# A change to a kernel

A Trainium2 kernel in raw Bass. Each change is traced through the code before it is run; then its result is given, and at the end why.

## The kernel

This version passes the check below. Parts that the changes do not touch are left out, as marked.

~~~python
from contextlib import ExitStack
import numpy as np
import concourse.bass as bass
from concourse import mybir
F32 = mybir.dt.float32
F16 = mybir.dt.float16
BF16 = mybir.dt.bfloat16
ALU = mybir.AluOpType
ACT = mybir.ActivationFunctionType
AX_X = mybir.AxisListType.X
RMAX = bass.bass_isa.ReduceOp.max
P = 128
D = 256
C = D // P
H = 16
HD = D // H
PAIRS = H // 2
T = 12544 // P
# ... lines 19 to 22 left out
VW = 32
HID = 1024
HC = HID // P
RING = 4
X_SCALE = 16.0
W_SCALE = 32.0
S_SCALE = 16.0
LN_EPS = 1e-5
RMS_EPS = 1e-6
ROUND = 12582912.0
NEG = -1e30
M_SCALE = 256.0
# ... lines 35 to 51 stand in the diff
def halves_swapped(ap):
    return ap.rearrange("p (h u e) -> p h u e", u=2, e=8)[:, :, ::-1, :]
# ... lines 54 to 57 left out
def perceiver_block(nc, A, out):
    with ExitStack() as ctx:
        def sb(name, shape, dt=F32):
            return ctx.enter_context(nc.sbuf_tensor(name, shape, dt))
        def ps(name, shape, dt=F32):
            return ctx.enter_context(nc.psum_tensor(name, shape, dt))
        def sem(name):
            return ctx.enter_context(nc.semaphore(name))
# ... lines 66 to 80 left out
        vt = sb("vt", [P, RING, H, VW])
# ... lines 82 to 86 left out
        cols = sb("cols", [P, 2 * C + HC])
        rows = sb("rows", [P, 7, D])
        idf = sb("idf", [P, P])
        idh = sb("idh", [P, P], F16)
        idb = sb("idb", [P, P], BF16)
        masks = sb("masks", [P, 2 + 8 + P])
        hmask = masks[:, 0:2]
        hmask8 = masks[:, 2:10]
        causal = masks[:, 10:10 + P]
        mhalf = sb("mhalf", [P, 1])
        ones = sb("ones", [P, P])
        crow = sb("crow", [P, 3 * D])
        ck = sb("ck", [P, D])
        xs = sb("xs", [P, D])
        res = sb("res", [P, D])
        st = sb("st", [P, 6])
        smv = sb("smv", [P, 2])
        sva = sb("sva", [P, 1])
        srs = sb("srs", [P, 1])
        tT = sb("tT", [P, C, P])
        qr = sb("qr", [P, D])
        norms = sb("norms", [P, 3 * H])
        roots = sb("roots", [P, 3 * H])
        kbnd = sb("kbnd", [P, H])
        bnd = sb("bnd", [P, H])
        bmx = sb("bmx", [P, 2])
        nbias = sb("nbias", [P, 1])
        flag = sb("flag", [P, 1], mybir.dt.int32)
# ... lines 115 to 126 stand in the diff
        alpha1 = sb("alpha1", [P, HC])
        flat = ctx_sb[:, :, :].rearrange("p t c -> p (t c)")
        used = [0]
        def late(n):
            used[0] += n
            assert used[0] <= T * D
            return flat[:, used[0] - n:used[0]]
        wog = late(4 * D).rearrange("p (w c n) -> p w c n", w=2, c=C)
# ... lines 135 to 157 stand in the diff
        betab = late(C * P).rearrange("p (c n) -> p c n", c=C)
        sq = late(C * D).rearrange("p (c n) -> p c n", c=C)
        xq, qb, qc, qs, csq, qsq = [late(D) for _ in range(6)]
        qp = late(3 * P).bitcast(F16).rearrange("p (a w n) -> p a w n", a=PAIRS, w=3)
# ... lines 162 to 168 left out
        g_max, g_run, g_one = late(H), late(H), late(2)
        g_row = late(P // 2).bitcast(F16)
        psS = [ps(f"psS{i}", [P, 8 * P]) for i in range(2)]
        psO = ps("psO", [P, 4 * P])
# ... lines 173 to 181 stand in the diff
        stats_s, mv_s, va_s, rs_s = [sem(n) for n in ("stats_s", "mv_s", "va_s", "rs_s")]
        xn_s, xhi_s, xlo_s, xt_ps, xt_sb = [sem(n) for n in ("xn_s", "xhi_s", "xlo_s", "xt_ps", "xt_sb")]
        kv_ps, kb_s, v_s, kc_s, ks_s, kr_s = [sem(n) for n in ("kv_ps", "kb_s", "v_s", "kc_s", "ks_s", "kr_s")]
        khi_s, klo_s, kt_ps, kt_sb = [sem(n) for n in ("khi_s", "klo_s", "kt_ps", "kt_sb")]
        sc_ps = [sem(f"sc_ps{i}") for i in range(2)]
# ... lines 187 to 194 stand in the diff
        GDVE = "st pad mv va xn hi lo xT kb kc ks kr khi khi2 klo khat mx0 mx1 run".split()
        GPE = "xT kv kT sc".split()
# ... lines 197 to 220 left out
        def _(sp):
            cv = A["ctx"].rearrange("(t p) c -> p t c", p=P)
# ... lines 223 to 244 left out
            AHEAD = 5
            FULL = T // RING
# ... lines 247 to 249 left out
            def group_tables(i):
                for k in range(RING):
                    tables(i * RING + k, k)
            with sp.Fori(1, AHEAD + 1) as i:
                tokens(i)
            sp.wait_ge(dve_s, dve("qhat"))
            for k in range(1, RING):
                sp.dma_start(qhat[0:96, k, :], qhat[0:96, 0, :]).then_inc(qh_in, 16)
            sp.wait_ge(dve_s, dve("flag"))
            with sp.If(sp.value_load(flag[0:1, 0:1]) > 0):
                exact_maximum()
            with sp.Fori(1, FULL - AHEAD) as i:
                tokens(i + AHEAD)
# ... lines 263 to 277 stand in the diff
        @block.gpsimd
        def _(g):
            g.memset(mhalf[:], -0.5)
            g.memset(vt[:].rearrange("p r h n -> p (r h n)"), 0.0).then_inc(pool_s, 1)
# ... lines 282 to 290 stand in the diff
                    rsqrt("x2_rs", "x2_va")
                if t == -4:
                    g.wait_ge(dve_s, dve("qb"))
                    g.wait_ge(rope0_in, 16)
                    g.tensor_tensor(qs.rearrange("p (h u e) -> p h u e", u=2, e=8), halves_swapped(qb),
                                    over_heads(rope[:, 0:1, HD:2 * HD]).rearrange("p h (u e) -> p h u e", u=2),
                                    ALU.mult).then_inc(pool_s, 1)
# ... lines 298 to 319 left out
            def exact_maximum():
                g.wait_ge(dve_s, dve("flag"))
                with g.If(g.value_load(flag[0:1, 0:1]) > 0):
                    with g.Fori(0, T) as t:
                        g.wait_ge(gdve_s, gdve(t, "va"))
# ... lines 325 to 332 stand in the diff
            a.dma_start(xs[:], A["x"][0]).then_inc(x_in, 16)
            a.dma_start(cols[:], A["cols"]).then_inc(cols_in, 16)
            a.dma_start(wkvq[:, :, 0:2 * D], A["wkvT"].rearrange("(c p) n -> p c n", p=P)).then_inc(wkv_in, 16)
            a.dma_start(wkvq[:, :, 2 * D:3 * D], A["wqT"].rearrange("(c p) n -> p c n", p=P)).then_inc(wq_in, 16)
            a.dma_start(idf[:], A["idf"]).then_inc(id_in, 16)
            a.dma_start(idh[:], A["idh"]).then_inc(id_in, 16)
            a.dma_start(masks[:], A["masks"]).then_inc(masks_in, 16)
            a.dma_start(khat[MROW:MROW + 1].rearrange("p r n -> p (r n)"), A["mk"]).then_inc(mrow_in, 16)
            a.dma_start(qhat[MROW:MROW + 1].rearrange("p r n -> p (r n)"), A["mq"]).then_inc(mrow_in, 16)
# ... lines 342 to 358 left out
            def slot(t, k, group):
# ... lines 360 to 374 left out
                if live(t + 2):
# ... lines 376 to 381 left out
                    a.activation(vt[:, r, :, 0:HD], psKV[:, D:2 * D].rearrange("p (h e) -> p h e", h=H), ACT.Copy,
                                 scale=1.0 / (X_SCALE * W_SCALE)).then_inc(v_s, 1)
                if live(t):
                    exps(t, k, 1)
            def exps(t, k, s):
# ... lines 387 to 389 left out
                if begun(t - 2):
                    a.wait_ge(pv_s[s], t - 1)
# ... lines 392 to 415 stand in the diff
                return te.matmul(o, l, r, start=start, stop=stop, **kw)
            def turn(name, dst, src, ident):
                for c in range(C):
                    ins = te.transpose(dst[:, c * P:(c + 1) * P], src[:, c * P:(c + 1) * P], ident)
                ins.then_inc(pe_s, 1)
# ... lines 421 to 431 left out
            def before(t):
                if t == -3:
# ... lines 434 to 437 left out
                    te.wait_ge(act_s, act("wsq"))
# ... lines 439 to 441 left out
                if t == -1:
                    te.wait_ge(dve_s, dve("qlo"))
                    for p in range(PAIRS):
                        ins = te.transpose(psO[:, :].bitcast(F16)[0:96, p * P:(p + 1) * P], qp[:, p].rearrange("p w n -> p (w n)"), idh[:])
# ... lines 446 to 451 stand in the diff
                    with te.Fori(0, T) as t:
                        te.wait_ge(gdve_s, gdve(t, "lo"))
                        for j in range(4):
                            ins = te.transpose(psO[:, :].bitcast(F16)[:, j * P:(j + 1) * P], g_split[:, j // 2, (j % 2) * P:(j % 2 + 1) * P], idh[:])
# ... lines 456 to 534 left out
            def product(name, o, lT, w, l_ready):
                te.wait_ge(dve_s, dve(l_ready))
                for c in range(C):
                    ins = mm(o, lT[:, c, :], w[:, c, :], c == 0, c == C - 1)
                ins.then_inc(pe_s, 1)
            def heads_back(name, src_ready):
                te.wait_ge(dve_s, dve(src_ready))
# ... lines 542 to 618 stand in the diff
        def _(v):
            def tt(o, x, y, op):
                return v.tensor_tensor(o, x, y, op)
            def ts(o, x, s1, s2, op0, op1=ALU.bypass):
                if s2 is None:
                    return v.tensor_scalar(o, x, s1, None, op0)
                return v.tensor_scalar(o, x, s1, s2, op0, op1)
            def magnitude(o, x):
                return v.scalar_tensor_tensor(out=o, in0=x, scalar=-1.0, in1=x, op0=ALU.mult, op1=ALU.max)
# ... lines 628 to 642 left out
            def before(t):
# ... lines 644 to 687 left out
                if t == -1:
# ... lines 689 to 694 left out
                    v.scalar_tensor_tensor(out=kbnd[:], in0=roots[:, H:2 * H], scalar=D ** 0.5 / W_SCALE, in1=roots[:, 2 * H:3 * H],
                                           op0=ALU.mult, op1=ALU.add).then_inc(dve_s, 1)
                    v.wait_ge(dve_s, dve("kbnd"))
                    tt(bnd[:], kbnd[:], roots[:, 0:H], ALU.mult).then_inc(dve_s, 1)
                    v.wait_ge(dve_s, dve("bnd"))
                    v.tensor_reduce(bmx[:, 0:1], bnd[:], AX_X, ALU.max).then_inc(dve_s, 1)
                if t == 0:
                    v.wait_ge(pool_s, pool("bmax"))
                    ts(nbias[:], bmx[:, 1:2], -HD ** -0.5, -1.0, ALU.mult, ALU.add).then_inc(dve_s, 1)
                    ts(flag[:], bmx[:, 1:2], SAFE * HD ** 0.5, None, ALU.is_gt).then_inc(dve_s, 1)
# ... lines 705 to 710 stand in the diff
                v.memset(g_q[MROW:MROW + 1, :], 0.0)
                v.tensor_copy(g_q[0:MROW, :], qhat[0:MROW, 0, :])
# ... lines 713 to 760 left out
            def slot(t, k, group):
# ... lines 762 to 800 left out
                if live(t + 2):
# ... lines 802 to 811 left out
                    v.tensor_tensor(kr[:, b, :], kc[:, b, :], ks[:, b, :], ALU.add).then_inc(kr_s, 1)
            slots(v, slot, before)
            def weighted(tag_r, tag_a, dst):
                o4 = psS[0][:, 0:4 * P].rearrange("p (h n) -> p h n", h=H)
                v.reciprocal(rden[:], o4[:, :, HD]).then_inc(dve_s, 1)
                v.wait_ge(dve_s, dve(tag_r))
                tt(dst.rearrange("p (h e) -> p h e", h=H), o4[:, :, 0:HD],
                             rden[:].unsqueeze(2).to_broadcast([P, H, HD]), ALU.mult).then_inc(dve_s, 1)
# ... lines 820 to 978 stand in the diff
    dist = np.abs(pos[None, :] - pos[:, None])
    bias = (np.exp(-dist * f(0.1)) - dist * f(0.05)).astype(f)
    at = ((np.arange(T * P, dtype=f) + f(0.5)) * f(P / (T * P)) - f(0.5)).astype(f)
# ... lines 982 to 1003 left out
def kernel(**inputs):
    import concourse.bacc as bacc
    from concourse.bass_utils import run_bass_kernel_spmd
    I = {n: np.asarray(v) for n, v in inputs.items()}
    x3 = lambda n: I["L0_" + n]
# ... lines 1009 to 1015 left out
    arrays = {
# ... lines 1017 to 1021 left out
        "mq": np.zeros((1, RING * H * P), np.float16),
        "wog": np.stack([chunks(x3("xattn_Wout")), chunks(x3("xattn_Wgate"))], axis=1),
# ... lines 1024 to 1029 stand in the diff
        "idh": np.eye(P, dtype=np.float16),
        "masks": masks,
# ... lines 1032 to 1037 left out
    A = {n: nc.dram_tensor(f"in_{n}", v.shape, mybir.dt.from_np(v.dtype), kind="ExternalInput").ap() for n, v in arrays.items()}
# ... lines 1039 to 1042 left out
~~~

## The check

Each version is built for the chip and then run in the instruction-level simulator with its race detector on. The run must end, and the outputs must be finite and agree with the reference within bounds. A version can fail by a data race, a semaphore race, a deadlock, NaN or inf, wrong values, a read of memory that it has not written, or a refusal by the build. The simulator fills memory that was never written with NaN and refuses most reads of bytes that still belong to an earlier tile. The race detector takes semaphore waits and drains, with what follows from them, as order. Queue order serves between TensorE's matmuls and transposes, except in the row-tile case below; on another engine it does not order a compute instruction's write after an earlier compute instruction's read, whatever the distance. It also counts as data races, when nothing orders them, two engines on one PSUM bank and 32-partition quadrant, reads included; two matmuls from different row tiles of one tiling mode into one bank and quadrant; and two Pool instructions in which different Q7 cores both read or both write the same 16 partitions, the cores being counted from each operand's start partition. A wait on an engine's compute instruction covers its earlier compute instructions. Most reads of SBUF or PSUM bytes last written under another tensor's name are refused, padding included.

## Change 1, to the kernel above

~~~diff
--- before.py
+++ after.py
@@ -35,17 +35,18 @@
 SAFE = 36.0
 def steps(names):
     names = names.split()
+    assert len(names) == len(set(names))
     return lambda name: names.index(name) + 1
 DVE_STEPS = """ones x_st x_mv x_va res x2_st x2_mv x2_va betab wgkv wgq xq kvlo ck qb qc qr qlo nw nc nq
     qhat kbnd bnd bmax nbias flag
-    osb idb rden att attc attT ae aeT z e1 gate dd dg x1 l1_st l1_mv l1_va h
-    wab wabs ws ws2 wr wt0 wt1 wtern ab1 ab2 alpha1 alpha2
-    rva hn rn mx mxc rsc sc cod0 cod1 cod codT tw q3 qkT0 qbd0 qkT1 qbd1 vv0 vv
-    sm smx smd pT osb2 rden2 y yva yn yrn ymx ymxc yrsc ysc ycod0 ycod1 ycod ycodT ytw yo x2
-    l2_st l2_mv l2_va l2 l2T oa ob out"""
-ACT_STEPS = "kvhi wsq xqT crow csq qhi qsq roots ez sg1 sg2 hsq ex ysq ge"
-PE_STEPS = """crow xqT q bnd qT oT attT ae aeT z wsum alpha1 alpha2
-    codT q3 qkT0 qkT1 sc pT o2 oT2 ycodT yo l2T hid out"""
+    idb cmask wab0 wab1 al10 ws ws2 wt0 wt1 wtern al11 alpha1 al2 osb dg0 dg1 alpha2
+    rden att attc attT ae aeT dd xr z dg x1 l1_st l1_mv l1_va h hv rva u mx mxc rr sc cq ck3 cv codq codk codv tw0 tw
+    codkT q2lo klo kT qbT mx0 sub0 mx1 sub1 mx2 sub2 mx3 sub3 pT3 rden2 y yu ymx yva ymxc yrr ysc yc ycod ycodT ytw0 ytw x2
+    l2_st l2_mv l2_va l2 x2b l2lo l2T oa out"""
+ACT_STEPS = """kvhi wsq xqT crow csq qhi qsq roots sg1 sg2 sigt gate expt
+    codqT codvT q2hi khi vv qaT ex0 ex1 pT0 ex2 pT1 ex3 pT2 ysq gelt l2hi"""
+PE_STEPS = """crow xqT q bnd qT wsum alpha2 oT attT ae aeT z
+    codqT codkT q3 k3 codvT v3 qaT qbT kT sc0 sc1 sc2 sc3 pT0 pT1 pT2 pT3 o2 ycodT yo l2T out"""
 POOL_STEPS = "vt0 vt x_rs x2_rs qs bmax l1_rs h_rs y_rs l2_rs"
 PRODS = ((0, 0), (0, 1), (1, 0), (1, 1), (2, 0), (3, 0))
 FIRST, LOOP0, LOOP1, LAST = -6, 4, 92, T + 1
@@ -115,12 +116,17 @@
         rden = sb("rden", [P, H])
         junk = sb("junk", [P, D])
         sqs = sb("sqs", [P, 1])
+        rms = sb("rms", [P, 1])
+        hvar = sb("hvar", [P, 1])
         mx3 = sb("mx3", [P, 3])
         mc3 = sb("mc3", [P, 3])
         ri3 = sb("ri3", [P, 3])
         sc3 = sb("sc3", [P, 3])
         tw = sb("tw", [P, 3])
         smx = sb("smx", [P, H])
+        warm = sb("warm", [P, 1])
+        al2 = sb("al2", [P, C])
+        cmask = sb("cmask", [P, P], BF16)
         wabs = sb("wabs", [P, 4])
         wsc = sb("wsc", [P, 4])
         wsr = sb("wsr", [P, 4])
@@ -135,23 +141,28 @@
         wat = late(8 * D).rearrange("p (w c n) -> p w c n", w=4, c=C)
         w1 = late(C * HID).rearrange("p (c n) -> p c n", c=C)
         w2 = late(HC * D).rearrange("p (c n) -> p c n", c=HC)
+        w1n = late(HC * D).rearrange("p (n c) -> p n c", n=HC)
+        w2n = late(C * HID).rearrange("p (c n) -> p c n", c=C)
         LATE_TILES = used[0] // D
         watt = late(4 * D).bitcast(BF16).rearrange("p (w c n) -> p w c n", w=4, c=C)
-        big = late(H * P)
-        big2 = late(H * P)
-        qbd = late(2 * 8 * P).rearrange("p (c h q) -> p c h q", c=C, h=8)
-        qkT = late(4 * P).rearrange("p (c a q) -> p c a q", c=C, a=2)
+        w1s = late(C * HID // 2).bitcast(F16).rearrange("p (c n) -> p c n", c=C)
+        wround = late(H * P)
+        big, big2, bigT = w1n.rearrange("p n c -> p (n c)"), w2n.rearrange("p c n -> p (c n)"), wround
         hidT = late(HC * P).rearrange("p (c q) -> p c q", c=HC)
-        rn = late(3 * D).rearrange("p (w n) -> p w n", w=3)
+        u = late(3 * D).rearrange("p (w n) -> p w n", w=3)
         codes = late(3 * D).rearrange("p (w n) -> p w n", w=3)
         codeb = late(3 * P).bitcast(BF16).rearrange("p (w n) -> p w n", w=3)
-        codeT = late(3 * P).bitcast(BF16).rearrange("p (w c q) -> p w c q", w=3, c=C)
-        q3 = late(3 * D).rearrange("p (w n) -> p w n", w=3)
+        codeT = late(3 * P).bitcast(BF16).rearrange("p (w n) -> p w n", w=3)
+        qsp = late(2 * D).bitcast(F16).rearrange("p (s h u e) -> p s h u e", s=2, h=H, u=2)
+        ksp = late(D).bitcast(F16).rearrange("p (h u e) -> p h u e", h=H, u=2)
+        qT = late(2 * D).bitcast(F16).rearrange("p (s n) -> p s n", s=2)
+        kT = late(D).bitcast(F16)
         vv = late(H * VW).rearrange("p (h n) -> p h n", h=H)
+        l2s = late(D).bitcast(F16).rearrange("p (s n) -> p s n", s=2)
+        l2T = late(D).bitcast(F16).rearrange("p (s c q) -> p s c q", s=2, c=C)
+        diag = late(2 * P).rearrange("p (c q) -> p c q", c=C)
         osb = late(4 * P)
-        att, ae, ez, ae_z, x1, hb, alpha2 = [late(D) for _ in range(7)]
-        ab1 = big.rearrange("p (c n) -> p c n", c=C)
-        ab2 = big2.rearrange("p (c n) -> p c n", c=HC)
+        att, ae, gate, ae_z, x0, x1, hb, alpha2, x2b = [late(D) for _ in range(9)]
         EARLY_TILE = 64
         used[0] = EARLY_TILE * D
         wkvq = late(3 * C * D).rearrange("p (c n) -> p c n", c=C)
@@ -173,9 +184,12 @@
         psKV = ps("psKV", [P, 2 * D])
         psKT = ps("psKT", [P, 512])
         psXT = ps("psXT", [P, 512])
+        banks = [psS[0][:, 0:512], psS[0][:, 512:1024], psS[1][:, 0:512], psS[1][:, 512:1024]]
+        def hid_bank(n):
+            return (banks + [psO, psKT, psXT])[n % 7][:, 0:P]
         ktv = psKT[:, :].bitcast(F16)
         xtv = psXT[:, :].bitcast(F16)
-        ctx_in, rows_in, late_in = [sem(n) for n in ("ctx_in", "rows_in", "late_in")]
+        ctx_in, rows_in, att_in, ffn_in, nat_in = [sem(n) for n in ("ctx_in", "rows_in", "att_in", "ffn_in", "nat_in")]
         x_in, cols_in, wkv_in, wq_in, id_in, masks_in = [sem(n) for n in ("x_in", "cols_in", "wkv_in", "wq_in", "id_in", "masks_in")]
         rope0_in, rope_in, mrow_in, qh_in = [sem(n) for n in ("rope0_in", "rope_in", "mrow_in", "qh_in")]
         tab_in = [sem(f"tab_in{k}") for k in range(RING)]
@@ -187,8 +201,7 @@
         ex_s = [sem(f"ex_s{i}") for i in range(2)]
         pv_s = [sem(f"pv_s{i}") for i in range(2)]
         out_s = sem("out_s")
-        x1_s = sem("x1_s")
-        tw_s = sem("tw_s")
+        hid_s, ge_s = sem("hid_s"), sem("ge_s")
         dve_s, act_s, pe_s, pool_s = [sem(n) for n in ("dve_s", "act_s", "pe_s", "pool_s")]
         dve, act, pe, pool = steps(DVE_STEPS), steps(ACT_STEPS), steps(PE_STEPS), steps(POOL_STEPS)
         gin_s, gdve_s, gpe_s, gpool_s, grow_s = [sem(n) for n in ("gin_s", "gdve_s", "gpe_s", "gpool_s", "grow_s")]
@@ -263,15 +276,20 @@
                 group_tables(i)
             sp.wait_ge(ctx_in, 16 * FULL)
             sp.dma_start(ctx_sb[:, FULL * RING:T, :], cv[:, FULL * RING:T, :]).then_inc(ctx_in, 16)
-            with sp.Fori(FULL - AHEAD, FULL) as i:
-                group_tables(i)
+            sp.wait_ge(xn_s, LATE_TILES)
+            sp.dma_start(wat, A["wat"]).then_inc(att_in, 16)
+            group_tables(FULL - AHEAD)
+            sp.dma_start(w1n, A["w1"].rearrange("(n p) c -> p n c", p=P)).then_inc(nat_in, 16)
+            group_tables(FULL - AHEAD + 1)
+            sp.dma_start(w2n, A["w2"].rearrange("(c p) n -> p c n", p=P)).then_inc(nat_in, 16)
+            group_tables(FULL - AHEAD + 2)
+            sp.dma_start(wog, A["wog"]).then_inc(att_in, 16)
+            group_tables(FULL - AHEAD + 3)
+            sp.dma_start(w1, A["w1T"].rearrange("(c p) n -> p c n", p=P)).then_inc(ffn_in, 16)
+            group_tables(FULL - AHEAD + 4)
+            sp.dma_start(w2, A["w2T"].rearrange("(c p) n -> p c n", p=P)).then_inc(ffn_in, 16)
             for t in range(FULL * RING, T):
                 tables(t, t % RING)
-            sp.wait_ge(xn_s, LATE_TILES)
-            sp.dma_start(wog, A["wog"]).then_inc(late_in, 16)
-            sp.dma_start(wat, A["wat"]).then_inc(late_in, 16)
-            sp.dma_start(w1, A["w1T"].rearrange("(c p) n -> p c n", p=P)).then_inc(late_in, 16)
-            sp.dma_start(w2, A["w2T"].rearrange("(c p) n -> p c n", p=P)).then_inc(late_in, 16)
             sp.wait_ge(dve_s, dve("out"))
             sp.dma_start(out[0], xs[:]).then_inc(out_s, 16)
             sp.wait_ge(out_s, 16)
@@ -282,9 +300,9 @@
             g.wait_ge(pool_s, pool("vt0"))
             g.memset(vt[:, :, :, HD:HD + 1].rearrange("p r h n -> p r (h n)"), 1.0).then_inc(pool_s, 1)
             g.wait_ge(pool_s, pool("vt"))
-            def rsqrt(name, step):
+            def rsqrt(name, step, dst=srs, src=sva):
                 g.wait_ge(dve_s, dve(step))
-                g.tensor_tensor(srs[:], sva[:], mhalf[:], ALU.pow).then_inc(pool_s, 1)
+                g.tensor_tensor(dst[:], src[:], mhalf[:], ALU.pow).then_inc(pool_s, 1)
             rsqrt("x_rs", "x_va")
             def before(t):
                 if t == -5:
@@ -325,8 +343,8 @@
                         g.tensor_tensor(g_rs, g_va, mhalf[:], ALU.pow).then_inc(gpool_s, 1)
             slots(g, slot, before)
             rsqrt("l1_rs", "l1_va")
-            rsqrt("h_rs", "rva")
-            rsqrt("y_rs", "yva")
+            rsqrt("h_rs", "rva", rms, hvar)
+            rsqrt("y_rs", "yva", rms, hvar)
             rsqrt("l2_rs", "l2_va")
         @block.scalar
         def _(a):
@@ -392,24 +410,53 @@
                 a.activation(pr[:, k % 2, s, :], psS[s][:, :], ACT.Exp, bias=nbias[:],
                              scale=1.0 / (S_SCALE * S_SCALE)).then_inc(ex_s[s], 1)
             slots(a, slot, before)
+            a.wait_ge(ffn_in, 32)
+            a.activation(w1s, w1, ACT.Sign).then_inc(act_s, 1)
+            a.activation(w2, w2, ACT.Sign).then_inc(act_s, 1)
+            a.activation(warm[:], mhalf[:], ACT.Sigmoid).then_inc(act_s, 1)
             a.wait_ge(dve_s, dve("z"))
-            a.activation(ez, ae_z, ACT.Exp, scale=-1.0).then_inc(act_s, 1)
-            a.wait_ge(dve_s, dve("alpha2"))
-            a.wait_ge(pe_s, pe("alpha2"))
-            a.activation(w1, w1, ACT.Sign).then_inc(act_s, 1)
-            a.activation(w2, w2, ACT.Sign).then_inc(act_s, 1)
-            a.wait_ge(dve_s, dve("h"))
-            a.activation(junk[:], hb, ACT.Square, accum_out=sqs[:]).then_inc(act_s, 1)
-            a.wait_ge(dve_s, dve("smd"))
-            a.activation(big2, big, ACT.Exp, scale=HD ** -0.5).then_inc(act_s, 1)
+            a.activation(gate, ae_z, ACT.Sigmoid).then_inc(act_s, 1)
+            a.wait_ge(act_s, act("gate"))
+            a.activation(warm[:], mhalf[:], ACT.Exp).then_inc(act_s, 1)
+            a.wait_ge(pe_s, pe("codqT"))
+            a.activation(codeT[:, 0, :], psXT[:, :].bitcast(BF16)[:, 0:D], ACT.Copy).then_inc(act_s, 1)
+            a.wait_ge(pe_s, pe("codvT"))
+            a.activation(codeT[:, 2, :], psS[1][:, 4 * P:8 * P].bitcast(BF16)[:, 0:D], ACT.Copy).then_inc(act_s, 1)
+            def by_head(ap):
+                return ap.rearrange("p (h u e) -> p h u e", h=H, u=1)
+            a.wait_ge(dve_s, dve("tw"))
+            a.wait_ge(pe_s, pe("q3"))
+            a.activation(qsp[:, 0], by_head(psKV[:, 0:D]).to_broadcast([P, H, 2, HD]), ACT.Copy, scale=tw[:, 0:1]).then_inc(act_s, 1)
+            a.wait_ge(pe_s, pe("k3"))
+            a.activation(ksp[:, :, 0:1, :], by_head(psKT[:, 0:D]), ACT.Copy, scale=tw[:, 1:2]).then_inc(act_s, 1)
+            a.wait_ge(pe_s, pe("v3"))
+            a.activation(vv[:, :, 0:HD], psS[1][:, 0:D].rearrange("p (h e) -> p h e", h=H), ACT.Copy, scale=tw[:, 2:3]).then_inc(act_s, 1)
+            a.wait_ge(pe_s, pe("qaT"))
+            a.activation(qT[:, 0, :], psO[:, :].bitcast(F16)[:, 0:4 * P], ACT.Copy).then_inc(act_s, 1)
+            def quarter_exp(g):
+                a.wait_ge(dve_s, dve(f"sub{g}"))
+                a.activation(big2[:, 4 * g * P:4 * (g + 1) * P], big[:, 4 * g * P:4 * (g + 1) * P], ACT.Exp,
+                             scale=HD ** -0.5).then_inc(act_s, 1)
+            def quarter_out(g):
+                a.wait_ge(pe_s, pe(f"pT{g}"))
+                a.activation(bigT[:, 4 * g * P:4 * (g + 1) * P], (psO, psKV, psKT, psXT)[g][:, :], ACT.Copy).then_inc(act_s, 1)
+            quarter_exp(0)
+            quarter_exp(1)
+            quarter_out(0)
+            quarter_exp(2)
+            quarter_out(1)
+            quarter_exp(3)
+            quarter_out(2)
             a.wait_ge(dve_s, dve("y"))
             a.activation(junk[:], att, ACT.Square, accum_out=sqs[:]).then_inc(act_s, 1)
-            for c in range(HC):
-                if c == 0:
-                    a.wait_ge(pe_s, pe("hid"))
-                ins = a.activation(hidT[:, c, :], psS[0][:, c * P:(c + 1) * P], ACT.Gelu,
-                                   bias=cols[:, 2 * C + c:2 * C + c + 1], scale=alpha1[:, c:c + 1])
-            ins.then_inc(act_s, 1)
+            a.wait_ge(act_s, act("expt"))
+            a.activation(warm[:], mhalf[:], ACT.Gelu).then_inc(act_s, 1)
+            a.wait_ge(dve_s, dve("l2"))
+            a.activation(l2s[:, 0, :], hb, ACT.Copy).then_inc(act_s, 1)
+            for n in range(HC):
+                a.wait_ge(hid_s, n + 1)
+                a.activation(hidT[:, n, :], hid_bank(n), ACT.Gelu, bias=cols[:, 2 * C + n:2 * C + n + 1],
+                             scale=alpha1[:, n:n + 1]).then_inc(ge_s, 1)
         @block.tensor
         def _(te):
             def mm(o, l, r, start, stop, **kw):
@@ -446,6 +493,9 @@
                     ins.then_inc(pe_s, 1)
                 if t == 0:
                     exact_maximum()
+                if t == T - 1:
+                    te.wait_ge(dve_s, dve("wab1"))
+                    mm(psXT[:, 0:4], ones[:], wabs[:], True, True).then_inc(pe_s, 1)
             def exact_maximum():
                 te.wait_ge(dve_s, dve("flag"))
                 with te.If(te.value_load(flag[0:1, 0:1]) > 0):
@@ -542,77 +592,103 @@
                 for g in range(4):
                     ins = te.transpose(psS[0][:, g * P:(g + 1) * P], osb[:, g * P:(g + 1) * P], idf[:])
                 ins.then_inc(pe_s, 1)
+            te.wait_ge(dve_s, dve("ws"))
+            te.wait_ge(dve_s, dve("dg1"))
+            for c in range(C):
+                ins = mm(psXT[:, c * P:(c + 1) * P], ones[:], diag[:, c, :], True, True)
+            ins.then_inc(pe_s, 1)
             heads_back("oT", "osb")
-            te.wait_ge(late_in, 64)
+            te.wait_ge(att_in, 32)
             te.wait_ge(dve_s, dve("attc"))
             turn("attT", psXT, att, idf[:])
             product("ae", psKV[:, 0:D], tT, wog[:, 0], "attT")
             te.wait_ge(dve_s, dve("ae"))
             turn("aeT", psXT, ae, idf[:])
             product("z", psKV[:, 0:D], tT, wog[:, 1], "aeT")
-            te.wait_ge(dve_s, dve("wabs"))
-            mm(psKT[:, 0:4], ones[:], wabs[:], True, True).then_inc(pe_s, 1)
-            te.wait_ge(dve_s, dve("ab1"))
-            for n in range(HC):
+            def codes_turned(name, w, dst, ready):
+                te.wait_ge(dve_s, dve(ready))
                 for c in range(C):
-                    ins = mm(psS[1][:, n:n + 1], ab1[:, c, n * P:(n + 1) * P], ones[:, 0:1], c == 0, c == C - 1)
+                    ins = te.transpose(dst[:, :].bitcast(BF16)[:, c * P:(c + 1) * P], codeb[:, w, c * P:(c + 1) * P], idb[:])
+                ins.then_inc(pe_s, 1)
+            def projected(name, w, dst, weights):
+                for c in range(C):
+                    ins = mm(dst[:, 0:D], codeT[:, w, c * P:(c + 1) * P], watt[:, weights, c, :], c == 0, c == C - 1)
+                ins.then_inc(pe_s, 1)
+            codes_turned("codqT", 0, psXT, "codq")
+            codes_turned("codkT", 1, psO, "codk")
+            te.wait_ge(act_s, act("codqT"))
+            projected("q3", 0, psKV, 0)
+            te.wait_ge(dve_s, dve("codkT"))
+            projected("k3", 1, psKT, 1)
+            codes_turned("codvT", 2, banks[3], "codv")
+            te.wait_ge(act_s, act("codvT"))
+            projected("v3", 2, banks[2], 2)
+            def parts_turned(name, dst, src):
+                for g in range(4):
+                    ins = te.transpose(dst[:, :].bitcast(F16)[:, g * P:(g + 1) * P], src.rearrange("p h u e -> p (h u e)")[:, g * P:(g + 1) * P], idh[:])
+                ins.then_inc(pe_s, 1)
+            te.wait_ge(act_s, act("q2hi"))
+            parts_turned("qaT", psO, qsp[:, 0])
+            te.wait_ge(dve_s, dve("q2lo"))
+            parts_turned("qbT", psKV, qsp[:, 1])
+            te.wait_ge(dve_s, dve("klo"))
+            parts_turned("kT", psXT, ksp)
+            te.wait_ge(act_s, act("vv"))
+            for g in range(4):
+                mm(banks[g].rearrange("p (h n) -> p h n", h=4), idb[:], cmask[:].unsqueeze(1).to_broadcast([P, 4, P]), True, False,
+                   skip_group_check=True)
+            te.wait_ge(dve_s, dve("kT"))
+            te.wait_ge(act_s, act("qaT"))
+            te.wait_ge(dve_s, dve("qbT"))
+            for j in range(4):
+                r = slice(32 * j, 32 * j + 32)
+                for g in range(4):
+                    for part in range(2):
+                        ins = mm(banks[j][:, g * P:(g + 1) * P], qT[r, part, g * P:(g + 1) * P], kT[r, g * P:(g + 1) * P], False,
+                                 part == 1, skip_group_check=True)
+                ins.then_inc(pe_s, 1)
+            def probs_turned(j):
+                te.wait_ge(act_s, act(f"ex{j}"))
+                for g in range(4):
+                    ins = te.transpose((psO, psKV, psKT, psXT)[j][:, g * P:(g + 1) * P], big2[:, (4 * j + g) * P:(4 * j + g + 1) * P], idf[:])
+                ins.then_inc(pe_s, 1)
+            def values_and_sums(j):
+                for g in range(4):
+                    h = 4 * g + j
+                    ins = mm(banks[0][:, h * VW:h * VW + HD + 1], bigT[:, (4 * j + g) * P:(4 * j + g + 1) * P], vv[:, h, 0:HD + 1], True, True)
+                return ins
+            probs_turned(0)
+            probs_turned(1)
+            te.wait_ge(act_s, act("pT0"))
+            values_and_sums(0)
+            probs_turned(2)
+            te.wait_ge(act_s, act("pT1"))
+            values_and_sums(1)
+            probs_turned(3)
+            te.wait_ge(act_s, act("pT2"))
+            values_and_sums(2)
+            te.wait_ge(dve_s, dve("pT3"))
+            values_and_sums(3).then_inc(pe_s, 1)
+            codes_turned("ycodT", 0, psXT, "ycod")
+            te.wait_ge(dve_s, dve("ycodT"))
+            projected("yo", 0, psKV, 3)
+            te.wait_ge(act_s, act("l2hi"))
+            te.wait_ge(dve_s, dve("l2lo"))
+            for p in range(2):
+                for c in range(C):
+                    ins = te.transpose(xtv[:, (2 * p + c) * P:(2 * p + c + 1) * P], l2s[:, p, c * P:(c + 1) * P], idh[:])
             ins.then_inc(pe_s, 1)
-            te.wait_ge(dve_s, dve("ab2"))
-            for n in range(HC):
-                ins = mm(psKV[:, D:2 * D], ones[:], ab2[:, n, :], n == 0, n == HC - 1)
-            ins.then_inc(pe_s, 1)
-            te.wait_ge(dve_s, dve("cod"))
-            xtb = psXT[:, :].bitcast(BF16)
-            for w in range(3):
-                for c in range(C):
-                    ins = te.transpose(xtb[:, (2 * w + c) * P:(2 * w + c + 1) * P], codeb[:, w, c * P:(c + 1) * P], idb[:])
-            ins.then_inc(pe_s, 1)
-            te.wait_ge(dve_s, dve("codT"))
-            for w in range(3):
-                for c in range(C):
-                    ins = mm(psS[0][:, w * D:(w + 1) * D], codeT[:, w, c, :], watt[:, w, c, :], c == 0, c == C - 1)
-            ins.then_inc(pe_s, 1)
-            te.wait_ge(dve_s, dve("q3"))
-            for c in range(C):
-                if c:
-                    te.wait_ge(dve_s, dve("qbd0"))
-                for w in range(2):
-                    ins = te.transpose(psXT[:, w * P:(w + 1) * P], q3[:, w, c * P:(c + 1) * P], idf[:])
-                ins.then_inc(pe_s, 1)
-            te.wait_ge(dve_s, dve("qbd1"))
-            for h in range(H):
-                ins = mm(psS[h // 8][:, (h % 8) * P:(h % 8 + 1) * P], qbd[:, h // 8, h % 8, :], qkT[:, h // 8, 1, :], True, True)
-            ins.then_inc(pe_s, 1)
-            te.wait_ge(act_s, act("ex"))
-            for h in range(H):
-                ins = te.transpose(psS[h // 8][:, (h % 8) * P:(h % 8 + 1) * P], big2[:, h * P:(h + 1) * P], idf[:])
-            ins.then_inc(pe_s, 1)
-            te.wait_ge(dve_s, dve("pT"))
-            for g in range(4):
-                for j in range(4):
-                    h = 4 * g + j
-                    ins = mm(psO[32 * j:32 * j + VW, g * P:(g + 1) * P], vv[:, h, :], big[:, h * P:(h + 1) * P], g == 0, True,
-                             skip_group_check=True)
-            ins.then_inc(pe_s, 1)
-            heads_back("oT2", "osb2")
-            te.wait_ge(dve_s, dve("ycod"))
-            for c in range(C):
-                ins = te.transpose(xtb[:, c * P:(c + 1) * P], codeb[:, 0, c * P:(c + 1) * P], idb[:])
-            ins.then_inc(pe_s, 1)
-            te.wait_ge(dve_s, dve("ycodT"))
-            for c in range(C):
-                ins = mm(psKV[:, 0:D], codeT[:, 0, c, :], watt[:, 3, c, :], c == 0, c == C - 1)
-            ins.then_inc(pe_s, 1)
-            te.wait_ge(dve_s, dve("l2"))
-            turn("l2T", psXT, hb, idf[:])
             te.wait_ge(dve_s, dve("l2T"))
             te.wait_ge(act_s, act("sg2"))
             for n in range(HC):
+                if n >= 7:
+                    te.wait_ge(ge_s, n - 6)
                 for c in range(C):
-                    ins = mm(psS[0][:, n * P:(n + 1) * P], w1[:, c, n * P:(n + 1) * P], tT[:, c, :], c == 0, c == C - 1)
-            ins.then_inc(pe_s, 1)
-            te.wait_ge(act_s, act("ge"))
+                    for p in range(2):
+                        ins = mm(hid_bank(n), w1s[:, c, n * P:(n + 1) * P], l2T[:, p, c, :], c + p == 0, c + p == 2)
+                ins.then_inc(hid_s, 1)
             for n in range(HC):
+                te.wait_ge(ge_s, n + 1)
                 ins = mm(psKV[:, 0:D], hidT[:, n, :], w2[:, n, :], n == 0, n == HC - 1)
             ins.then_inc(pe_s, 1)
         @block.vector
@@ -705,6 +781,40 @@
                     v.wait_ge(dve_s, dve("flag"))
                     with v.If(v.value_load(flag[0:1, 0:1]) > 0):
                         exact_maximum()
+                if t == 93:
+                    v.tensor_copy(idb[:], idf[:]).then_inc(dve_s, 1)
+                    v.tensor_copy(cmask[:], causal).then_inc(dve_s, 1)
+                    v.memset(vv[:, :, HD:HD + 1], 1.0)
+                    v.memset(qsp[:, 1, :, 1:2, :], 0.0)
+                if t == 94:
+                    v.wait_ge(att_in, 32)
+                    mean_parts(0)
+                if t == 95:
+                    mean_parts(2)
+                if t == 96:
+                    v.wait_ge(nat_in, 32)
+                    v.tensor_reduce(alpha1[:, 0:HC // 2], w1n[:, 0:HC // 2, :], AX_X, ALU.add, apply_absolute_value=True).then_inc(dve_s, 1)
+                if t == 98:
+                    v.wait_ge(pe_s, pe("wsum"))
+                    ts(wsc[:], psXT[:, 0:4], 1.0 / (D * D), 1e-5, ALU.mult, ALU.max).then_inc(dve_s, 1)
+                    v.wait_ge(dve_s, dve("ws"))
+                    v.reciprocal(wsr[:], wsc[:]).then_inc(dve_s, 1)
+                    v.wait_ge(dve_s, dve("ws2"))
+                    for w in range(4):
+                        ins = ts(wround[:, w * C * D:(w + 1) * C * D], wat[:, w].rearrange("p c n -> p (c n)"), wsr[:, w:w + 1], 1.0,
+                                 ALU.mult, ALU.min)
+                    ins.then_inc(dve_s, 1)
+                    v.wait_ge(dve_s, dve("wt0"))
+                    ts(wround, wround, -1.0, ROUND, ALU.max, ALU.add).then_inc(dve_s, 1)
+                    v.wait_ge(dve_s, dve("wt1"))
+                    ts(watt.rearrange("p w c n -> p (w c n)"), wround, -ROUND, None, ALU.add).then_inc(dve_s, 1)
+                    v.tensor_reduce(alpha1[:, HC // 2:HC], w1n[:, HC // 2:HC, :], AX_X, ALU.add, apply_absolute_value=True).then_inc(dve_s, 1)
+                    v.wait_ge(dve_s, dve("al11"))
+                    ts(alpha1[:], alpha1[:], 1.0 / D, None, ALU.mult).then_inc(dve_s, 1)
+                    v.tensor_reduce(al2[:], w2n, AX_X, ALU.add, apply_absolute_value=True).then_inc(dve_s, 1)
+            def mean_parts(w):
+                v.tensor_reduce(wabs[:, w:w + 2], wat[:, w:w + 2].rearrange("p w c n -> p w (c n)"), AX_X, ALU.add,
+                                apply_absolute_value=True).then_inc(dve_s, 1)
             def exact_maximum():
                 v.wait_ge(rope_in, 16)
                 v.memset(g_k[MROW:MROW + 1, :], M_SCALE)
@@ -820,159 +930,111 @@
                 v.wait_ge(dve_s, dve(tag_a))
             v.wait_ge(pv_s[1], T)
             v.tensor_copy(osb, psO[:, :]).then_inc(dve_s, 1)
-            v.wait_ge(dve_s, dve("osb"))
-            v.tensor_copy(idb[:], idf[:]).then_inc(dve_s, 1)
-            v.wait_ge(dve_s, dve("idb"))
+            v.wait_ge(dve_s, dve("al2"))
+            for c in range(C):
+                ts(diag[:, c, :], idf[:], al2[:, c:c + 1], 1.0 / HID, ALU.mult, ALU.mult).then_inc(dve_s, 1)
+            v.wait_ge(pe_s, pe("alpha2"))
+            v.tensor_copy(alpha2, psXT[:, 0:D]).then_inc(dve_s, 1)
             v.wait_ge(pe_s, pe("oT"))
             weighted("rden", "att", att)
             tt(att, att, crow[:, D:2 * D], ALU.add).then_inc(dve_s, 1)
-            v.wait_ge(dve_s, dve("attc"))
             v.wait_ge(pe_s, pe("attT"))
             v.tensor_copy(tT[:].rearrange("p c q -> p (c q)"), psXT[:, 0:D]).then_inc(dve_s, 1)
-            v.wait_ge(dve_s, dve("attT"))
             v.wait_ge(rows_in, 16)
             v.wait_ge(pe_s, pe("ae"))
             tt(ae, psKV[:, 0:D], rows[:, 0, :], ALU.add).then_inc(dve_s, 1)
-            v.wait_ge(dve_s, dve("ae"))
             v.wait_ge(pe_s, pe("aeT"))
             v.tensor_copy(tT[:].rearrange("p c q -> p (c q)"), psXT[:, 0:D]).then_inc(dve_s, 1)
-            v.wait_ge(dve_s, dve("aeT"))
+            tt(ae, ae, res[:], ALU.subtract).then_inc(dve_s, 1)
+            v.tensor_tensor(x0, xs[:], res[:], ALU.add).then_inc(dve_s, 1)
             v.wait_ge(pe_s, pe("z"))
             tt(ae_z, psKV[:, 0:D], rows[:, 1, :], ALU.add).then_inc(dve_s, 1)
-            v.wait_ge(dve_s, dve("z"))
-            v.wait_ge(act_s, act("ez"))
-            ts(ez, ez, 1.0, None, ALU.add).then_inc(dve_s, 1)
-            v.wait_ge(dve_s, dve("e1"))
-            v.reciprocal(ez, ez).then_inc(dve_s, 1)
-            v.wait_ge(dve_s, dve("gate"))
-            tt(ae, ae, res[:], ALU.subtract).then_inc(dve_s, 1)
-            v.wait_ge(dve_s, dve("dd"))
-            tt(ae, ae, ez, ALU.mult).then_inc(dve_s, 1)
+            v.wait_ge(act_s, act("gate"))
+            v.wait_ge(dve_s, dve("xr"))
+            tt(ae, ae, gate, ALU.mult).then_inc(dve_s, 1)
             v.wait_ge(dve_s, dve("dg"))
-            v.tensor_tensor(x1, xs[:], res[:], ALU.add).then_inc(x1_s, 1)
-            v.wait_ge(x1_s, 1)
-            tt(x1, x1, ae, ALU.add).then_inc(dve_s, 1)
+            tt(x1, x0, ae, ALU.add).then_inc(dve_s, 1)
             v.wait_ge(dve_s, dve("x1"))
             norm("l1", x1)
             centred("h", hb, x1, "l1_rs")
-            magnitude(big, wat.rearrange("p w c n -> p (w c n)")).then_inc(dve_s, 1)
-            v.wait_ge(dve_s, dve("wab"))
-            v.tensor_reduce(wabs[:], big.rearrange("p (w n) -> p w n", w=4), AX_X, ALU.add).then_inc(dve_s, 1)
-            v.wait_ge(dve_s, dve("wabs"))
-            v.wait_ge(pe_s, pe("wsum"))
-            ts(wsc[:], psKT[:, 0:4], 1.0 / (D * D), 1e-5, ALU.mult, ALU.max).then_inc(dve_s, 1)
-            v.wait_ge(dve_s, dve("ws"))
-            v.reciprocal(wsr[:], wsc[:]).then_inc(dve_s, 1)
-            v.wait_ge(dve_s, dve("ws2"))
-            tt(big.rearrange("p (w n) -> p w n", w=4), wat.rearrange("p w c n -> p w (c n)"),
-                        wsr[:].unsqueeze(2).to_broadcast([P, 4, 2 * D]), ALU.mult).then_inc(dve_s, 1)
-            v.wait_ge(dve_s, dve("wr"))
-            ts(big, big, 1.0, -1.0, ALU.min, ALU.max).then_inc(dve_s, 1)
-            v.wait_ge(dve_s, dve("wt0"))
-            ts(big, big, ROUND, None, ALU.add).then_inc(dve_s, 1)
-            v.wait_ge(dve_s, dve("wt1"))
-            ts(watt.rearrange("p w c n -> p (w c n)"), big, -ROUND, None, ALU.add).then_inc(dve_s, 1)
-            v.wait_ge(dve_s, dve("wtern"))
-            magnitude(ab1.rearrange("p c n -> p (c n)"), w1.rearrange("p c n -> p (c n)")).then_inc(dve_s, 1)
-            v.wait_ge(dve_s, dve("ab1"))
-            magnitude(ab2.rearrange("p c n -> p (c n)"), w2.rearrange("p c n -> p (c n)")).then_inc(dve_s, 1)
-            v.wait_ge(dve_s, dve("ab2"))
-            v.wait_ge(pe_s, pe("alpha1"))
-            ts(alpha1[:], psS[1][:, 0:HC], 1.0 / D, None, ALU.mult).then_inc(dve_s, 1)
-            v.wait_ge(dve_s, dve("alpha1"))
-            v.wait_ge(pe_s, pe("alpha2"))
-            ts(alpha2, psKV[:, D:2 * D], 1.0 / HID, None, ALU.mult).then_inc(dve_s, 1)
-            v.wait_ge(dve_s, dve("alpha2"))
-            def quantised(tag, n, gains, rms_ready):
-                v.wait_ge(act_s, act(rms_ready))
-                ts(sva[:], sqs[:], 1.0 / D, RMS_EPS, ALU.mult, ALU.add).then_inc(dve_s, 1)
-                v.wait_ge(dve_s, dve({"": "rva", "y": "yva"}[tag]))
-                v.wait_ge(pool_s, pool({"": "h_rs", "y": "y_rs"}[tag]))
-                src = hb if tag == "" else att
-                ts(junk[:], src[:], srs[:], None, ALU.mult).then_inc(dve_s, 1)
-                v.wait_ge(dve_s, dve(tag + ("hn" if tag == "" else "n")))
-                r = rn[:, 0:n, :]
-                tt(r, junk[:].unsqueeze(1).to_broadcast([P, n, D]), gains, ALU.mult).then_inc(dve_s, 1)
-                v.wait_ge(dve_s, dve(tag + "rn"))
-                v.tensor_reduce(mx3[:, 0:n], r, AX_X, ALU.max, apply_absolute_value=True).then_inc(dve_s, 1)
+            v.scalar_tensor_tensor(out=hvar[:], in0=smv[:, 1:2], scalar=srs[:], in1=srs[:], op0=ALU.mult, op1=ALU.mult).then_inc(dve_s, 1)
+            v.wait_ge(dve_s, dve("hv"))
+            ts(hvar[:], hvar[:], RMS_EPS, None, ALU.add).then_inc(dve_s, 1)
+            v.wait_ge(dve_s, dve("rva"))
+            def gained(tag, n, src, gains):
+                tt(u[:, 0:n, :], src.unsqueeze(1).to_broadcast([P, n, D]), gains, ALU.mult).then_inc(dve_s, 1)
+                v.wait_ge(dve_s, dve(tag + "u"))
+                v.tensor_reduce(mx3[:, 0:n], u[:, 0:n, :], AX_X, ALU.max, apply_absolute_value=True).then_inc(dve_s, 1)
+            def code_scales(tag, n, root):
+                v.wait_ge(pool_s, pool(root))
                 v.wait_ge(dve_s, dve(tag + "mx"))
-                ts(mc3[:, 0:n], mx3[:, 0:n], 1e-5, None, ALU.max).then_inc(dve_s, 1)
+                ts(mc3[:, 0:n], mx3[:, 0:n], rms[:], 1e-5, ALU.mult, ALU.max).then_inc(dve_s, 1)
                 v.wait_ge(dve_s, dve(tag + "mxc"))
                 v.reciprocal(ri3[:, 0:n], mc3[:, 0:n]).then_inc(dve_s, 1)
-                v.wait_ge(dve_s, dve(tag + "rsc"))
-                ts(sc3[:, 0:n], ri3[:, 0:n], 127.0, None, ALU.mult).then_inc(dve_s, 1)
+                v.wait_ge(dve_s, dve(tag + "rr"))
+                ts(sc3[:, 0:n], ri3[:, 0:n], rms[:], 127.0, ALU.mult, ALU.mult).then_inc(dve_s, 1)
                 v.wait_ge(dve_s, dve(tag + "sc"))
-                cd = codes[:, 0:n, :]
-                tt(cd, r, sc3[:, 0:n].unsqueeze(2).to_broadcast([P, n, D]), ALU.mult).then_inc(dve_s, 1)
-                v.wait_ge(dve_s, dve(tag + "cod0"))
-                ts(cd, cd, ROUND, None, ALU.add).then_inc(dve_s, 1)
-                v.wait_ge(dve_s, dve(tag + "cod1"))
-                ts(codeb[:, 0:n, :], cd, -ROUND, None, ALU.add).then_inc(dve_s, 1)
-                v.wait_ge(dve_s, dve(tag + "cod"))
-                v.wait_ge(pe_s, pe(tag + "codT"))
-                v.tensor_copy(codeT[:, 0:n].rearrange("p w c q -> p (w c q)"), psXT[:, :].bitcast(BF16)[:, 0:n * D]).then_inc(dve_s, 1)
-                v.wait_ge(dve_s, dve(tag + "codT"))
-            quantised("", 3, rows[:, 3:6, :], "hsq")
-            v.tensor_tensor(tw[:], mc3[:], wsc[:, 0:3], ALU.mult).then_inc(tw_s, 1)
-            v.wait_ge(tw_s, 1)
-            ts(tw[:], tw[:], 1.0 / 127, None, ALU.mult).then_inc(dve_s, 1)
+            gained("", 3, hb, rows[:, 3:6, :])
+            code_scales("", 3, "h_rs")
+            for w in range(3):
+                ts(codes[:, w, :], u[:, w, :], sc3[:, w:w + 1], ROUND, ALU.mult, ALU.add).then_inc(dve_s, 1)
+            for w in range(3):
+                v.wait_ge(dve_s, dve(("cq", "ck3", "cv")[w]))
+                ts(codeb[:, w, :], codes[:, w, :], -ROUND, None, ALU.add).then_inc(dve_s, 1)
+            ts(tw[:], mc3[:], 1.0 / 127, None, ALU.mult).then_inc(dve_s, 1)
+            v.wait_ge(dve_s, dve("tw0"))
+            v.tensor_tensor(tw[:], tw[:], wsc[:, 0:3], ALU.mult).then_inc(dve_s, 1)
+            v.wait_ge(pe_s, pe("codkT"))
+            v.tensor_copy(codeT[:, 1, :], psO[:, :].bitcast(BF16)[:, 0:D]).then_inc(dve_s, 1)
             v.wait_ge(dve_s, dve("tw"))
-            v.wait_ge(pe_s, pe("q3"))
-            tt(q3, psS[0][:, 0:3 * D].rearrange("p (w n) -> p w n", w=3), tw[:].unsqueeze(2).to_broadcast([P, 3, D]), ALU.mult).then_inc(dve_s, 1)
-            v.wait_ge(dve_s, dve("q3"))
-            for c in range(C):
-                v.wait_ge(pe_s, pe(f"qkT{c}"))
-                v.tensor_copy(qkT[:, c].rearrange("p a q -> p (a q)"), psXT[:, 0:2 * P]).then_inc(dve_s, 1)
-                v.wait_ge(dve_s, dve(f"qkT{c}"))
-                tt(qbd[:, c], qkT[:, c, 0:1, :].to_broadcast([P, 8, P]), hmask8.unsqueeze(2).to_broadcast([P, 8, P]), ALU.mult).then_inc(dve_s, 1)
-                v.wait_ge(dve_s, dve(f"qbd{c}"))
-            v.tensor_copy(vv, vt[:, 0]).then_inc(dve_s, 1)
-            v.wait_ge(dve_s, dve("vv0"))
-            v.tensor_copy(vv[:, :, 0:HD], q3[:, 2, :].rearrange("p (h e) -> p h e", h=H)).then_inc(dve_s, 1)
-            v.wait_ge(dve_s, dve("vv"))
-            v.wait_ge(pe_s, pe("sc"))
-            bh = big.rearrange("p (h q) -> p h q", h=H)
-            for s in range(2):
-                ins = tt(bh[:, 8 * s:8 * s + 8, :], psS[s][:, :].rearrange("p (h q) -> p h q", h=8),
-                         causal.unsqueeze(1).to_broadcast([P, 8, P]), ALU.add)
-            ins.then_inc(dve_s, 1)
-            v.wait_ge(dve_s, dve("sm"))
-            v.tensor_reduce(smx[:], bh, AX_X, ALU.max).then_inc(dve_s, 1)
-            v.wait_ge(dve_s, dve("smx"))
-            tt(bh, bh, smx[:].unsqueeze(2).to_broadcast([P, H, P]), ALU.subtract).then_inc(dve_s, 1)
-            v.wait_ge(dve_s, dve("smd"))
-            v.wait_ge(pe_s, pe("pT"))
-            for s in range(2):
-                ins = v.tensor_copy(big[:, s * 8 * P:(s + 1) * 8 * P], psS[s][:, :])
-            ins.then_inc(dve_s, 1)
-            v.wait_ge(dve_s, dve("pT"))
+            v.wait_ge(act_s, act("q2hi"))
+            v.scalar_tensor_tensor(out=qsp[:, 1, :, 0:1, :], in0=psKV[:, 0:D].rearrange("p (h u e) -> p h u e", h=H, u=1),
+                                   scalar=tw[:, 0:1], in1=qsp[:, 0, :, 0:1, :], op0=ALU.mult, op1=ALU.subtract).then_inc(dve_s, 1)
+            v.wait_ge(act_s, act("khi"))
+            v.scalar_tensor_tensor(out=ksp[:, :, 1:2, :], in0=psKT[:, 0:D].rearrange("p (h u e) -> p h u e", h=H, u=1),
+                                   scalar=tw[:, 1:2], in1=ksp[:, :, 0:1, :], op0=ALU.mult, op1=ALU.subtract).then_inc(dve_s, 1)
+            v.wait_ge(pe_s, pe("kT"))
+            v.tensor_copy(kT, xtv[:, 0:4 * P]).then_inc(dve_s, 1)
+            v.tensor_copy(qT[:, 1, :], psKV[:, :].bitcast(F16)[:, 0:4 * P]).then_inc(dve_s, 1)
+            for g in range(4):
+                v.wait_ge(pe_s, pe(f"sc{g}"))
+                sg = banks[g].rearrange("p (h n) -> p h n", h=4)
+                m = smx[:, 4 * g:4 * g + 4]
+                v.tensor_reduce(m, sg, AX_X, ALU.max).then_inc(dve_s, 1)
+                v.wait_ge(dve_s, dve(f"mx{g}"))
+                tt(big[:, 4 * g * P:4 * (g + 1) * P].rearrange("p (h n) -> p h n", h=4), sg, m.unsqueeze(2).to_broadcast([P, 4, P]),
+                   ALU.subtract).then_inc(dve_s, 1)
+            v.wait_ge(pe_s, pe("pT3"))
+            v.tensor_copy(bigT[:, 12 * P:16 * P], psXT[:, :]).then_inc(dve_s, 1)
             v.wait_ge(pe_s, pe("o2"))
-            v.tensor_copy(osb, psO[:, :]).then_inc(dve_s, 1)
-            v.wait_ge(dve_s, dve("osb2"))
-            v.wait_ge(pe_s, pe("oT2"))
             weighted("rden2", "y", att)
-            quantised("y", 1, rows[:, 6:7, :], "ysq")
-            v.tensor_tensor(tw[:, 0:1], mc3[:, 0:1], wsc[:, 3:4], ALU.mult).then_inc(tw_s, 1)
-            v.wait_ge(tw_s, 2)
-            ts(tw[:, 0:1], tw[:, 0:1], 1.0 / 127, None, ALU.mult).then_inc(dve_s, 1)
+            gained("y", 1, att, rows[:, 6:7, :])
+            v.wait_ge(act_s, act("ysq"))
+            ts(hvar[:], sqs[:], 1.0 / D, RMS_EPS, ALU.mult, ALU.add).then_inc(dve_s, 1)
+            code_scales("y", 1, "y_rs")
+            ts(codes[:, 0, :], u[:, 0, :], sc3[:, 0:1], ROUND, ALU.mult, ALU.add).then_inc(dve_s, 1)
+            v.wait_ge(dve_s, dve("yc"))
+            ts(codeb[:, 0, :], codes[:, 0, :], -ROUND, None, ALU.add).then_inc(dve_s, 1)
+            v.wait_ge(pe_s, pe("ycodT"))
+            v.tensor_copy(codeT[:, 0, :], psXT[:, :].bitcast(BF16)[:, 0:D]).then_inc(dve_s, 1)
+            ts(tw[:, 0:1], mc3[:, 0:1], 1.0 / 127, None, ALU.mult).then_inc(dve_s, 1)
+            v.wait_ge(dve_s, dve("ytw0"))
+            v.tensor_tensor(tw[:, 0:1], tw[:, 0:1], wsc[:, 3:4], ALU.mult).then_inc(dve_s, 1)
             v.wait_ge(dve_s, dve("ytw"))
             v.wait_ge(pe_s, pe("yo"))
-            ts(junk[:], psKV[:, 0:D], tw[:, 0:1], None, ALU.mult).then_inc(dve_s, 1)
-            v.wait_ge(dve_s, dve("yo"))
-            tt(x1, x1, junk[:], ALU.add).then_inc(dve_s, 1)
+            v.scalar_tensor_tensor(out=x1, in0=psKV[:, 0:D], scalar=tw[:, 0:1], in1=x1, op0=ALU.mult, op1=ALU.add).then_inc(dve_s, 1)
             v.wait_ge(dve_s, dve("x2"))
             norm("l2", x1)
             centred("l2", hb, x1, "l2_rs")
+            tt(x2b, x1, rows[:, 2, :], ALU.add).then_inc(dve_s, 1)
+            v.wait_ge(act_s, act("l2hi"))
+            tt(l2s[:, 1, :], hb, l2s[:, 0, :], ALU.subtract).then_inc(dve_s, 1)
             v.wait_ge(pe_s, pe("l2T"))
-            v.tensor_copy(tT[:].rearrange("p c q -> p (c q)"), psXT[:, 0:D]).then_inc(dve_s, 1)
-            v.wait_ge(dve_s, dve("l2T"))
+            v.tensor_copy(l2T.rearrange("p s c q -> p (s c q)"), xtv[:, 0:4 * P]).then_inc(dve_s, 1)
             v.wait_ge(pe_s, pe("out"))
             tt(junk[:], psKV[:, 0:D], alpha2, ALU.mult).then_inc(dve_s, 1)
             v.wait_ge(dve_s, dve("oa"))
-            tt(junk[:], junk[:], rows[:, 2, :], ALU.add).then_inc(dve_s, 1)
-            v.wait_ge(dve_s, dve("ob"))
-            tt(xs[:], junk[:], x1, ALU.add).then_inc(dve_s, 1)
-            v.wait_ge(dve_s, dve("out"))
+            tt(xs[:], junk[:], x2b, ALU.add).then_inc(dve_s, 1)
 def bias_factors():
     f = np.float32
     pos = np.arange(P, dtype=f)
@@ -1024,6 +1086,8 @@
         "wat": np.stack([chunks(x3("attn_w" + n)) for n in "qkvo"], axis=1),
         "w1T": x3("ffn_w1").T,
         "w2T": x3("ffn_w2").T,
+        "w1": x3("ffn_w1"),
+        "w2": x3("ffn_w2"),
         "cols": np.concatenate([x3("xattn_gamma").reshape(C, P), x3("xattn_beta").reshape(C, P), x3("ffn_b1").reshape(HC, P)]).T,
         "rows": np.concatenate([x3("xattn_b_out"), x3("xattn_b_gate"), x3("ffn_b2")] + [x3("attn_g" + n) for n in "qkvo"]),
         "idf": np.eye(P, dtype=np.float32),
~~~

### Trace

1. Hunks in order.
- Step lists renamed, uniqueness assert added.
- New tiles rms, hvar, warm, al2, cmask.
- Late region: w1n, w2n, w1s, wround, qsp, ksp, qT, kT, l2s, l2T, diag, x0, x2b; big, big2, bigT alias w1n, w2n, wround.
- `banks` are four halves of psS; `hid_bank(n)` cycles 7 banks; semaphores att_in, ffn_in, nat_in, hid_s, ge_s.
- SP: six weight DMAs move ahead, between table groups.
- Pool: rsqrt takes dst and src.
- ACT: new tail with Sign, Sigmoid, PSUM copies, quarter Exp, Gelu.
- PE: wsum at t == T-1, new tail with row-tiled scores.
- DVE: weight work at t = 93 to 98, new tail.
- Host: "w1", "w2".

2. Space. T = 98, T*D = 25088. Before LATE_TILES: 1024 + 2048*5 = 11264, so LATE_TILES = 44. After it: watt 1024, w1s 1024, wround 2048, hidT 1024, u 768, codes 768, codeb 384, codeT 384, qsp 512, ksp 256, qT 512, kT 256, vv 512, l2s 256, l2T 256, diag 256, osb 512, nine of 256 = 2304; sum 13056, end 24320 ≤ 25088. The assert holds. The region passes tile 64 (16384) and ends at tile 95. qsp starts at 18688 (tile 73), vv at 20224 (tile 79). The memsets at t == 93 follow reads of those context tiles; the slot lines ordering them are left out.

3. Step counts. DVE after flag: idb cmask (93), wab0 (94), wab1 (95), al10 (96), ws ws2 wt0 wt1 wtern al11 alpha1 al2 (98), osb dg0 dg1 alpha2, then the tail through `oa out`: the increments match, with norm and centred left out. PE: wsum at t = 97, alpha2, oT, and on to out match. ACT: sg1 sg2 sigt gate expt through l2hi match. With LOOP1 = 92 and LAST = 99, t = 93 to 98 lie outside the loop; `slots` is left out.

4. Cycles. PE wsum at 97 waits wab1 (DVE 95); DVE ws at 98 waits wsum. PE alpha2 waits dg1; DVE alpha2 waits PE alpha2, which precedes oT. DVE at 94 waits `att_in` 32, which needs wog, issued after `group_tables(21)` (FULL = 24, tiles 84 to 87). DVE at 96 needs nat_in, issued earlier still. Gelu n waits hid_s n+1; PE n = 7 waits ge_s 1, given by n = 0. No cycle appears in the printed lines. Every wait on att_in, nat_in, ffn_in is for the full 32 of two DMAs.

5. psXT in the loop. wsum writes `psXT[:, 0:4]` at t = 97 after wab1; the in-loop xT readers are left out. DVE reads it after `pe("wsum")`; PE overwrites after `dve("ws")`. DVE alpha2 copy precedes attc, which attT waits for. This chain is ordered.

6. Writes after reads on DVE. `tt(ae, ae, res)` (dd): PE reads of ae are covered by `pe("aeT")`. codes, u, mx3, mc3 in the y round follow waits on rden2 and y, which cover the first round. `tw[:, 0:1]` rewrite: ACT q2hi is covered through DVE's wait on it. `xs` final write follows the wait on xr. big = w1n is written at sub0, after waits on later DVE steps than al11. big2 = w2n is written by ACT after sub0, later than al2. bigT = wround is written by ACT after pT0, behind sub0 and so behind wtern. All are covered.

7. warm. Three ACT writes. Exp waits gate, covering sigt; Gelu waits expt. mhalf is covered through nbias and bmax.

8. q2hi and q2lo. ACT reads psKV after q3; DVE reads it after `act("q2hi")`; qbT overwrites psKV after q2lo. psKT: khi, then klo after `act("khi")`. psO: qaT overwrites what DVE codkT read; k3 waited for codkT earlier. psXT: kT after codqT, waited by q3. DVE's qbT copy reads psKV after `pe("kT")`, which covers PE qbT. The broadcast `[P, H, 2, HD]` has three free dimensions on a PSUM read, which has no dtype limit.

9. Mask matmuls. `mm(banks[g]..., idb, cmask broadcast, True, False)`: 512 columns, one bank each, both operands BF16. banks[2] was read by vv, waited for directly; banks[3] by codvT, covered. banks[0] and [1] were last read by att. first_mm clears the bank and sets all 512 bits, so the scores accumulate on the mask.

10. Score matmuls. j = 0: `qT[0:32]`, `kT[0:32]` into banks[0]; j = 3: rows 96:128 into banks[3]. Does the row-tile rule bite? The Trainium skill, PSUM — Partial Sum Buffer, states that different row tiles must not reach the same bank at once. Each j owns its bank, so no two 32-row tiles share one. The mask matmul uses K = 128, another tiling mode, and queue order serves. Next writer of banks[0]: `values_and_sums(0)`, after ex1 and pT0, hence after sub0 and sc0. DVE reads banks[2] and [3] while PE writes banks[0]: distinct banks.

11. Values. Head h = 4g + j occupies columns 32h of the flat layout, so transpose g puts it on partitions 32j, matching `r`. Part 0: [qhi, qhi]·[khi, klo]; part 1: [qlo, 0]·[khi, klo]. The zero comes from the memset at t == 93, covered by later DVE increments. Bank j, block g is head 4g + j; bigT block 4j + g meets `vv[:, h]`. Output at h*32 to h*32+17; `weighted` reads columns 0 to 16 of each, all written after sub0. Each is a single start-and-stop matmul, and clearing bits leaves data intact.

12. Quarter transposes. psO after qaT (covered by ex0), psKV and psXT after DVE qbT and kT, psKT after klo. ycodT into psXT follows the wait on DVE pT3; yo into psKV follows pT2.

13. Hidden layer. (c, p) runs (0,0) start, (0,1), (1,0), (1,1); c + p == 2 only at the last, so stop is right. n = 6 writes psXT after `dve("l2T")`; n = 7 reuses banks[0] after ge_s 1. The out group in psKV waits ge_s n+1. DVE l2lo reads hb after l2hi, which follows l2. alpha1 is covered through l2.

14. Scales. hvar = var·rs² + eps equals mean(hb²) + eps if hb = (x − mean)·rs; centred is left out. `srs` is rewritten by l2_rs long after hv. mc3 = max(mx·rms, 1e-5), codes = u·127·rms/mc3, as before. al2 row sums through ones·diag give alpha2 per output column. Sign of w1 is exact in F16. NEG fits BF16.

15. Weighing. No printed line shows a certain fault. Possible ones, in order: a builder refusal of the stride-0 moving operand cmask or of the row tile at partition 96, a row-tile conflict flagged against the mask matmul, a race in the unseen slot code. The riskiest new access is the score accumulation, closed by `mm(banks[j]...` giving each row tile its own bank. The forecast is a pass, with moderate confidence.

Verdict before the run: it passes the check (chance of passing: 57 in 100).

### Result

The version passed the check.

## Why change 1 passed

A near version failed with a data race:

~~~text
PsumBankConflict: PSUM bank conflict (core 0): PE WRITE(psS0) and the earlier PE WRITE(psS0) both use PSUM bank 0, partitions 0-31, and nothing orders them: the earlier instruction is PE instruction #4179 and engine PE is only synchronized with PE instructions through #4173. PSUM collision: two Tensor Engine matmuls from different row tiles (stationary operands at SBUF partitions 0 and 32, tiling mode 32x128) write the same PSUM bank quadrant (partitions 0-127 and 0-127) without ordering. The PE array runs different row tiles of one tiling mode concurrently; on trn2 this is NRT error 1004 (PSUM_COLLISION) at 4 or more fp32 columns per matmul and silently wrong sums at 1-2 columns.
[cut]
~~~

From that version to this one:

~~~diff
--- before.py
+++ after.py
@@ -641,19 +641,20 @@
             te.wait_ge(act_s, act("qaT"))
             te.wait_ge(dve_s, dve("qbT"))
-            for g in range(4):
-                for j in range(4):
-                    r = slice(32 * j, 32 * j + 32)
+            for j in range(4):
+                r = slice(32 * j, 32 * j + 32)
+                for g in range(4):
                     for part in range(2):
-                        ins = mm(banks[g][:, j * P:(j + 1) * P], qT[r, part, g * P:(g + 1) * P], kT[r, g * P:(g + 1) * P], False,
+                        ins = mm(banks[j][:, g * P:(g + 1) * P], qT[r, part, g * P:(g + 1) * P], kT[r, g * P:(g + 1) * P], False,
                                  part == 1, skip_group_check=True)
                 ins.then_inc(pe_s, 1)
-            def probs_turned(g):
-                te.wait_ge(act_s, act(f"ex{g}"))
-                for h in range(4 * g, 4 * g + 4):
-                    ins = te.transpose((psO, psKV, psKT, psXT)[g][:, (h % 4) * P:(h % 4 + 1) * P], big2[:, h * P:(h + 1) * P], idf[:])
+            def probs_turned(j):
+                te.wait_ge(act_s, act(f"ex{j}"))
+                for g in range(4):
+                    ins = te.transpose((psO, psKV, psKT, psXT)[j][:, g * P:(g + 1) * P], big2[:, (4 * j + g) * P:(4 * j + g + 1) * P], idf[:])
                 ins.then_inc(pe_s, 1)
-            def values_and_sums(g):
-                for h in range(4 * g, 4 * g + 4):
-                    ins = mm(banks[0][:, h * VW:h * VW + HD + 1], bigT[:, h * P:(h + 1) * P], vv[:, h, 0:HD + 1], True, True)
+            def values_and_sums(j):
+                for g in range(4):
+                    h = 4 * g + j
+                    ins = mm(banks[0][:, h * VW:h * VW + HD + 1], bigT[:, (4 * j + g) * P:(4 * j + g + 1) * P], vv[:, h, 0:HD + 1], True, True)
                 return ins
             probs_turned(0)
~~~

The riskiest place is the score accumulation. With `r = slice(32 * j, 32 * j + 32)`, `qT[r, ...]` and `kT[r, ...]` start at partitions 0, 32, 64 and 96: four row tiles, each writing all 128 output partitions. The deciding rule comes from the Trainium skill, PSUM — Partial Sum Buffer: different row tiles may not write one bank and quadrant at once, and software must order them. The message states the same rule with the same column thresholds.

The protecting line is `mm(banks[j][:, g * P:(g + 1) * P], ...)`: the bank index equals the row-tile index, so a bank's eight score matmuls come from one tile.

The near version wrote `banks[g][:, j * P:(j + 1) * P]`, putting all four tiles in one bank with no wait between them. The message names psS0, bank 0 and stationary partitions 0 and 32, so g = 0 with j = 0 against j = 1; which `part` is not named. Disjoint columns did not help.

The swap makes block g of bank j head 4g + j, and `values_and_sums` follows with `h = 4 * g + j`. The earlier kernel's scores used full 128-partition `qbd` operands, so no row tiles arose. The chip was not run.

The trace in hindsight. The forecast was right. Step 10 decided it ("Each j owns its bank"); step 11 confirmed the head remap.

Step 1, "six weight DMAs move ahead", is false: four move (wat, wog, w1, w2) and two are new (w1n, w2n). Step 9, "banks[0] and [1] were last read by att", is false for banks[1]: `weighted` reads `psS[0][:, 0:4 * P]`, banks[0] only; the last printed reader of banks[1] is the loop's Exp, covered by `act("vv")`.

Steps 2, 3, 5 and 14 rested on left-out lines. For the build and simulator only, the pass settles the stride-0 cmask operand, the tile at partition 96, the mask matmul's order and the slot code.

To carry over. When a change slices matmul operands into 32-partition row tiles, check that each PSUM bank and quadrant is written by only one row tile of that tiling mode, or that a wait or an explicit drain separates the tiles; disjoint columns and queue order do not suffice. If the bank index is swapped for this, follow the new head-to-block mapping through every later consumer.
